# A change to a kernel

A Trainium2 kernel in Tile for eight cores. Each change is traced through the code before it is run; then its result is given, and at the end why.

## The inputs

From the reference program:

~~~python
kernel_name = 'mk_seq_preln_d1_jaxref_r8_f9361c'
~~~

The reference program's inputs, by name, type and shape, before any split over the cores:

~~~text
L0_attn_hidden_states: bfloat16 [4, 512, 512]
L0_attn_q_weight: bfloat16 [512, 512]
L0_attn_q_scale: bfloat16 [512]
L0_attn_k_weight: bfloat16 [128, 512]
L0_attn_k_scale: bfloat16 [128]
L0_attn_v_weight: bfloat16 [128, 512]
L0_attn_v_scale: bfloat16 [128]
L0_attn_o_weight: bfloat16 [512, 512]
L0_attn_o_scale: bfloat16 [512]
L0_ffn_w1: bfloat16 [1792, 512]
L0_ffn_mean_w1: bfloat16 [1792, 512]
L0_ffn_w2: bfloat16 [512, 1792]
L0_ffn_mean_w2: bfloat16 [512, 1792]
L0_ffn_w3: bfloat16 [1792, 512]
L0_ffn_mean_w3: bfloat16 [1792, 512]
~~~

## The kernel

This version passes the check below.

~~~python
from contextlib import ExitStack
import concourse.bass as bass
from concourse import masks, mybir
AX = ("core_a", "core_b", "hbm")
G8 = [list(range(8))]
F32 = mybir.dt.float32
BF = mybir.dt.bfloat16
F16 = mybir.dt.float16
ALU = mybir.AluOpType
ACT = mybir.ActivationFunctionType
X = mybir.AxisListType.X
HID = 512
INTER = 1792
SHI = INTER // 8
MSC = 256.0
TB = 2.0**50
def input_shard_spec():
    return {
        "L0_attn_hidden_states": (("core_a", "core_b"), None, None),
        "L0_attn_o_weight": (AX, None),
        "L0_attn_o_scale": (AX,),
        "L0_ffn_w1": (AX, None),
        "L0_ffn_mean_w1": (AX, None),
        "L0_ffn_w3": (AX, None),
        "L0_ffn_mean_w3": (AX, None),
        "L0_ffn_w2": (AX, None),
        "L0_ffn_mean_w2": (AX, None),
    }
def kernel(tc, ins, outs):
    nc = tc.nc
    out = outs[0]
    A = {k.replace("L0_attn_", "").replace("L0_ffn_", "f_"): v for k, v in ins.items()}
    ENG = mybir.EngineType
    with ExitStack() as es:
        const = es.enter_context(tc.sbuf_pool(name="const", bufs=1))
        wk2 = es.enter_context(tc.sbuf_pool(name="wk2", bufs=2))
        wkp = es.enter_context(tc.sbuf_pool(name="wkp", bufs=10))
        psx = es.enter_context(tc.psum_pool(name="psx", bufs=2))
        psm = es.enter_context(tc.psum_pool(name="psm", bufs=3))
        pss = es.enter_context(tc.psum_pool(name="pss", bufs=1))
        es.enter_context(tc.manual_schedule(engines={ENG.PE, ENG.Activation, ENG.DVE, ENG.Pool, ENG.SP}))
        x = A["hidden_states"]
        x_all = const.tile([128, 4, HID], BF, name="x_all")
        wn = const.tile([128, 6, HID], BF, name="wn")
        xv = x[0].rearrange("(t p) f -> p t f", p=128)
        qv = A["q_weight"][:, :].rearrange("(t p) f -> p t f", p=128)
        scb = const.tile([128, 8], BF, name="scb")
        nc.sync.dma_start(out=x_all[:, 0:2, :], in_=xv[:, 0:2, :])
        nc.scalar.dma_start(out=wn[:, 4, :], in_=A["k_weight"][:, :])
        nc.sync.dma_start(out=x_all[:, 2:4, :], in_=xv[:, 2:4, :])
        nc.sync.dma_start(out=wn[:, 0:2, :], in_=qv[:, 0:2, :])
        nc.scalar.dma_start(out=scb[:, 4:5], in_=A["k_scale"][:].rearrange("(p o) -> p o", o=1))
        nc.sync.dma_start(out=scb[:, 0:4], in_=A["q_scale"][:].rearrange("(t p) -> p t", p=128))
        nc.sync.dma_start(out=wn[:, 2:4, :], in_=qv[:, 2:4, :])
        fw = const.tile([112, 2, 2, HID], BF, name="fw")
        fm = const.tile([112, 2, 2, HID], BF, name="fm")
        for w, nm in ((0, "1"), (1, "3")):
            nc.sync.dma_start(out=fw[:, w, :, :], in_=A["f_w" + nm][:, :].rearrange("(c p) f -> p c f", p=112))
            nc.sync.dma_start(out=fm[:, w, :, :], in_=A["f_mean_w" + nm][:, :].rearrange("(c p) f -> p c f", p=112))
        fw2 = const.tile([128, 896], BF, name="fw2")
        fm2 = const.tile([128, 896], BF, name="fm2")
        nc.sync.dma_start(out=fw2[:], in_=A["f_w2"][:, :].rearrange("h (two f) -> (h two) f", two=2))
        nc.sync.dma_start(out=fm2[:], in_=A["f_mean_w2"][:, :].rearrange("h (two f) -> (h two) f", two=2))
        nc.sync.dma_start(out=wn[:, 5, :], in_=A["v_weight"][:, :])
        nc.sync.dma_start(out=scb[:, 5:6], in_=A["v_scale"][:].rearrange("(p o) -> p o", o=1))
        wo = const.tile([64, HID], BF, name="wo")
        nc.sync.dma_start(out=wo[:], in_=A["o_weight"][:, :])
        nc.sync.dma_start(out=scb[:64, 6:7], in_=A["o_scale"][:].rearrange("(p o) -> p o", o=1))
        wz = const.tile([128, 512], BF, name="wz")
        nc.vector.memset(wz[:].bitcast(F32), 0.0)
        half = const.tile([128, 1], F32, name="half")
        nc.vector.memset(half[:], -0.5)
        selq = const.tile([128, 2, 4, 4, 32], F16, name="selq")
        nc.vector.memset(selq[:].rearrange("p t r j s -> p (t r j s)").bitcast(F32), 0.0)
        selk = const.tile([128, 8, 32], F16, name="selk")
        nc.vector.memset(selk[:].rearrange("p g s -> p (g s)").bitcast(F32), 0.0)
        mpads = []
        for i in range(4):
            mp = const.tile([128, 4, 128], BF, name=f"mpad{i}")
            nc.vector.memset(mp[:].rearrange("p r s -> p (r s)").bitcast(F32), 0.0)
            mpads.append(mp)
        pid = nc.vector.partition_id()
        dume = const.tile([128, 1], F32, name="dume")
        nc.scalar.activation(out=dume[:], in_=half[:], func=ACT.Exp)
        id16 = const.tile([128, 128], F16, name="id16")
        masks.make_identity(nc, id16[:])
        WqT = const.tile([128, 2, 4, 4, 4, 32], F16, name="WqT")
        WkT = const.tile([128, 4, 8, 32], F16, name="WkT")
        nc.gpsimd.memset(WkT[:].rearrange("p k g s -> p (k g) s")[:, :, 16:32].bitcast(F32), 0.0)
        nc.gpsimd.memset(WqT[:].rearrange("p a k r j s -> p (a k r j) s")[:, :, 16:32].bitcast(F32), 0.0)
        idb = const.tile([128, 128], BF, name="idb")
        nc.vector.tensor_copy(out=idb[:], in_=id16[:])
        kb = const.tile([128, 1], F32, name="kb")
        idr = id16[:].rearrange("p (j s) -> p j s", s=32)
        nc.vector.tensor_reduce(out=kb[:], in_=idr[:, :, 16:17], axis=mybir.AxisListType.XY, op=ALU.add)
        nc.vector.tensor_scalar(out=kb[:], in0=kb[:], scalar1=MSC, scalar2=None, op0=ALU.mult)
        nc.vector.tensor_copy(out=selk[:, :, 0:16], in_=id16[:].rearrange("p (g s) -> p g s", s=16))
        for tp in range(2):
            for jl in range(2):
                nc.vector.tensor_copy(out=selq[:, tp, :, 2 * tp + jl, 0:16],
                                      in_=id16[:, jl * 64:(jl + 1) * 64].rearrange("p (r s) -> p r s", s=16))
        for i in range(6):
            wps = psx.tile([128, 512], F32, name="wps", tag="ex")
            nc.tensor.matmul(wps[:], lhsT=wz[:, 0:128], rhs=wz[:], start=True, stop=True)
        xnT = const.tile([128, 4, 512], F16, name="xnT")
        asum = const.tile([128, 8], F32, name="asum")
        cs = const.tile([128, 8], F32, name="cs")
        ch = const.tile([128, 8], F16, name="ch")
        WvT = const.tile([128, 4, 128], F16, name="WvT")
        def stats(xt, nm):
            st = wk2.tile([128, 6], F32, name="st" + nm)
            nc.vector.bn_stats(out=st[:], in_=xt)
            return st
        def rstd2(sts, nm):
            n = len(sts)
            mv = wk2.tile([128, n, 2], F32, name="mv" + nm)
            for i, st in enumerate(sts):
                nc.vector.bn_aggr(out=mv[:, i, :], in_=st[:])
            ve = wk2.tile([128, n], F32, name="ve" + nm)
            nc.vector.tensor_scalar(out=ve[:], in0=mv[:, :, 1], scalar1=1e-5, scalar2=None, op0=ALU.add)
            rs = wk2.tile([128, n], F32, name="rs" + nm)
            nc.gpsimd.tensor_tensor(out=rs[:], in0=ve[:], in1=half[:].to_broadcast([128, n]), op=ALU.pow)
            return mv, rs
        def wabs(t):
            src, n = (wn[:, t, :], 128) if t < 6 else (wo[:], 64)
            junk = wk2.tile([128, HID], BF, name="junk")
            nc.scalar.activation(out=junk[:n], in_=src, func=ACT.Abs, accum_out=asum[:n, t:t + 1])
        def wscale(lo, hi, n=128):
            nc.vector.scalar_tensor_tensor(out=cs[:n, lo:hi], in0=asum[:n, lo:hi], scalar=HID * 1e-8,
                                           in1=scb[:n, lo:hi], op0=ALU.max, op1=ALU.mult)
        idp = idb[:].rearrange("p (j r s) -> p r j s", j=2, r=4)
        def wtrans(t):
            if t == 4:
                tp = psx.tile([128, 4, 128], BF, name="wtp", tag="ex")
                for k in range(4):
                    nc.tensor.transpose(tp[:, k, :], wn[:, t, k * 128:(k + 1) * 128], idb[:])
                nc.scalar.activation(out=WkT[:].rearrange("p k g s -> p (k g) s")[:, :, 0:16],
                                     in_=tp[:].rearrange("p k (e s) -> p (k e) s", s=16), func=ACT.Sign)
            else:
                tp = psx.tile([128, 4, 4, 2, 16], F32, name="wtq", tag="ex")
                for k in range(4):
                    nc.tensor.matmul(tp[:, k], lhsT=wn[:, t, k * 128:(k + 1) * 128], rhs=idp, start=True, stop=True)
                j0 = 2 * (t % 2)
                nc.scalar.activation(out=WqT[:, t // 2].rearrange("p k r j s -> p (k r) j s")[:, :, j0:j0 + 2, 0:16],
                                     in_=tp[:].rearrange("p k r j s -> p (k r) j s"), func=ACT.Sign)
        sgs, Ds = {}, {}
        def wsg(t, dt):
            n = 128 if t < 6 else 64
            src = wn[:, t, :] if t < 6 else wo[:]
            wabs(t)
            sg = const.tile([128, HID], dt, name=f"sg{t}")
            nc.scalar.activation(out=sg[:n], in_=src, func=ACT.Sign)
            sgs[t] = sg
        def wD(t, dt):
            n = 128 if t < 6 else 64
            wscale(t, t + 1, n)
            D = const.tile([128, 128], dt, name=f"D{t}")
            idt = idb if dt == BF else id16
            nc.vector.tensor_scalar(out=D[:n, :n], in0=idt[:n, :n], scalar1=cs[:n, t:t + 1], scalar2=1.0 / HID,
                                    op0=ALU.mult, op1=ALU.mult)
            Ds[t] = D
        def wT(t, dst):
            n = 128 if t < 6 else 64
            tp = psm.tile([128, 4, n], F32, name=f"dtp{t}", tag="mx")
            for k in range(4):
                nc.tensor.matmul(tp[:, k, :], lhsT=sgs[t][:n, k * 128:(k + 1) * 128], rhs=Ds[t][:n, :n], start=True,
                                 stop=True)
            nc.scalar.copy(out=dst[:], in_=tp[:])
        cqk = const.tile([128, 2, 4], F32, name="cqk")
        ckp = const.tile([128, 2], F32, name="ckp")
        def kscale():
            wscale(4, 5)
            nc.vector.tensor_scalar(out=ch[:, 4:5], in0=cs[:, 4:5], scalar1=1.0 / HID, scalar2=None, op0=ALU.mult)
            ps = psm.tile([128, 2], F32, name="ckps", tag="mx")
            for a in range(2):
                nc.tensor.matmul(ps[:, a:a + 1], lhsT=selk[:, 4 * a:4 * a + 4, :].rearrange("p g s -> p (g s)"),
                                 rhs=ch[:, 4:5], start=True, stop=True)
            nc.vector.tensor_copy(out=ckp[:], in_=ps[:])
        def qsc_a(a):
            wscale(2 * a, 2 * a + 2)
            nc.vector.tensor_scalar(out=ch[:, 2 * a:2 * a + 2], in0=cs[:, 2 * a:2 * a + 2], scalar1=1.0 / HID, scalar2=None,
                                    op0=ALU.mult)
        def qsc_b(a):
            ps = psm.tile([128, 4], F32, name="cqps", tag="mx")
            for r in range(4):
                for tp in range(2):
                    nc.tensor.matmul(ps[:, r:r + 1], lhsT=selq[:, tp, r].rearrange("p j s -> p (j s)"),
                                     rhs=ch[:, 2 * a + tp:2 * a + tp + 1], start=tp == 0, stop=tp == 1)
            nc.vector.tensor_scalar(out=cqk[:, a, :], in0=ps[:], scalar1=0.25, scalar2=ckp[:, a:a + 1],
                                    op0=ALU.mult, op1=ALU.mult)
        def xnorm(t, mv, rs, i):
            xn = wk2.tile([128, HID], F16, name="xn")
            nc.vector.tensor_scalar(out=xn[:], in0=x_all[:, t, :], scalar1=mv[:, i, 0:1], scalar2=rs[:, i:i + 1],
                                    op0=ALU.subtract, op1=ALU.mult)
            return xn
        def xtrans(t, xn):
            tp = psm.tile([128, 4, 128], F16, name="tp", tag="mx")
            for k in range(4):
                nc.tensor.transpose(tp[:, k, :], xn[:, k * 128:(k + 1) * 128], id16[:])
            return tp
        def xevac(t, tp, act):
            dst = xnT[:, :, t * 128:(t + 1) * 128]
            if act:
                nc.scalar.copy(out=dst, in_=tp[:])
            else:
                nc.vector.tensor_copy(out=dst, in_=tp[:])
        KT = const.tile([128, 2, 512], F16, name="KT")
        KTm = const.tile([128, 2, 4, 512], F16, name="KTm")
        for a in range(2):
            nc.gpsimd.memset(KTm[:, a].rearrange("p j k -> p (j k)").bitcast(F32), 0.0)
        JO = (2, 3, 0, 1)
        def kproj(a, h, pool, tag):
            ps = pool.tile([128, 256], F32, name="kps", tag=tag)
            c = slice(h * 256, (h + 1) * 256)
            for k in range(4):
                nc.tensor.matmul(ps[:], lhsT=WkT[:, k, 4 * a:4 * a + 4, :].rearrange("p j s -> p (j s)"),
                                 rhs=xnT[:, k, c], start=k == 0, stop=k == 3)
            return ps
        def kevac0(h, ps):
            c = slice(h * 256, (h + 1) * 256)
            for j in JO:
                g = slice(32 * j, 32 * j + 32)
                if h == 0:
                    nc.scalar.activation(out=KTm[g, 0, j, c], in_=ps[g, :], func=ACT.Identity, bias=kb[g])
                else:
                    nc.vector.tensor_scalar(out=KTm[g, 0, j, c], in0=ps[g, :], scalar1=kb[g], scalar2=None, op0=ALU.add)
        kt1 = const.tile([128, 512], F16, name="kt1")
        def kevac1(h, ps):
            nc.scalar.activation(out=kt1[:, h * 256:(h + 1) * 256], in_=ps[:], func=ACT.Identity, bias=kb[:])
        def kmask1():
            for j in JO:
                g = slice(32 * j, 32 * j + 32)
                nc.gpsimd.tensor_copy(out=KTm[g, 1, j, :], in_=kt1[g, :])
        QT = const.tile([128, 2, 4, 256], F16, name="QT")
        xo = const.tile([128, 4, 256], F16, name="xo")
        def qproj(a, r, pool, tag):
            ps = pool.tile([128, 256], F32, name="qps", tag=tag)
            for k in range(4):
                nc.tensor.matmul(ps[:], lhsT=WqT[:, a, k, r].rearrange("p j s -> p (j s)"), rhs=xo[:, k, :],
                                 start=k == 0, stop=k == 3)
            nc.scalar.activation(out=QT[:, a, r, :], in_=ps[:], func=ACT.Copy, scale=cqk[:, a, r:r + 1])
        V = const.tile([128, 4, 8, 17], BF, name="V")
        vps = {}
        def vproj(pool, tag, ts):
            if ts[0] == 0:
                vpt = pool.tile([128, 4, 128], F32, name="vps", tag=tag)
                vps[0] = vpt
            ps = vps[0]
            for t in ts:
                for k in range(4):
                    nc.tensor.matmul(ps[:, t, :], lhsT=xnT[:, k, t * 128:(t + 1) * 128], rhs=WvT[:, k, :],
                                     start=k == 0, stop=k == 3)
            if ts[-1] == 3:
                nc.scalar.copy(out=V[:, :, :, 0:16], in_=ps[:].rearrange("p t (g d) -> p t g d", d=16))
        def warm(n):
            for i in range(n):
                wps = psm.tile([128, 512], F32, name="wps2", tag="mx")
                nc.tensor.matmul(wps[:], lhsT=wz[:, 0:128], rhs=wz[:], start=True, stop=True)
        wabs(4)
        wtrans(4)
        warm(2)
        s0 = stats(x_all[:, 0, :], "a")
        s1 = stats(x_all[:, 1, :], "b")
        mv0, rs0 = rstd2([s0, s1], "a")
        s2 = stats(x_all[:, 2, :], "a")
        s3 = stats(x_all[:, 3, :], "b")
        mv1, rs1 = rstd2([s2, s3], "a")
        wtrans(0)
        warm(2)
        wabs(0)
        wabs(1)
        xn0 = xnorm(0, mv0, rs0, 0)
        xn1 = xnorm(1, mv0, rs0, 1)
        tp0 = xtrans(0, xn0)
        tp1 = xtrans(1, xn1)
        xevac(0, tp0, True)
        xevac(1, tp1, True)
        wtrans(1)
        kscale()
        xn2 = xnorm(2, mv1, rs1, 0)
        xn3 = xnorm(3, mv1, rs1, 1)
        tp2 = xtrans(2, xn2)
        tp3 = xtrans(3, xn3)
        xevac(2, tp2, False)
        xevac(3, tp3, True)
        k0 = kproj(0, 0, psx, "ex")
        k1 = kproj(0, 1, psm, "mx")
        wtrans(2)
        nc.vector.tensor_copy(out=xo[:], in_=xnT[:, :, bass.ds((pid % 2) * 256, 256)])
        qsc_a(0)
        kevac0(1, k1)
        kevac0(0, k0)
        qsc_b(0)
        qproj(0, 0, psm, "mx")
        qproj(0, 1, psm, "mx")
        wabs(2)
        W13 = const.tile([128, 8, INTER], BF, name="W13")
        W2 = const.tile([128, 8, 14, 64], BF, name="W2")
        Wo = const.tile([128, 8, 4, 64], BF, name="Wo")
        sW13 = const.tile([128, 8, SHI], BF, name="sW13")
        sW2 = const.tile([128, 14, 64], BF, name="sW2")
        sWo = const.tile([128, 4, 64], BF, name="sWo")
        every = const.tile([128, 8, 4], F32, name="every")
        d = const.tile([112, 2, 2, HID], BF, name="d")
        d2 = const.tile([128, 896], BF, name="d2")
        co = const.tile([128, 4], F32, name="co")
        sd = const.tile([112, 2, 2, HID], BF, name="sd")
        sd2 = const.tile([128, 896], BF, name="sd2")
        nco = const.tile([128, 4], F32, name="nco")
        flat = lambda ap: ap.rearrange("p c f -> p (c f)")
        ones = const.tile([128, 128], F32, name="ones")
        nc.gpsimd.memset(ones[:], 1.0)
        part = const.tile([128, 4], F32, name="part")
        nc.gpsimd.memset(part[:], 0.0)
        nc.gpsimd.memset(V[:, :, :, 16:17], 1.0)
        def fp_d(w):
            a, b, o, t = (fw[:, w], fm[:, w], d[:, w], sd[:, w]) if w < 2 else (fw2[:], fm2[:], d2[:], sd2[:])
            nc.gpsimd.tensor_tensor(out=o, in0=a, in1=b, op=ALU.subtract)
            nc.gpsimd.tensor_scalar(out=t, in0=o, scalar1=TB, scalar2=TB, op0=ALU.mult, op1=ALU.mult)
        for w in range(3):
            fp_d(w)
        pidg = nc.gpsimd.partition_id()
        x_own = const.tile([128, 2, HID], BF, name="x_own")
        def xown():
            nc.gpsimd.tensor_copy(out=x_own[:], in_=x_all[:, bass.ds((pidg % 2) * 2, 2), :])
        def fp_abs(w):
            jf = wk2.tile([128, 1024], BF, name="junkf")
            if w < 2:
                nc.scalar.activation(out=jf[:112, :], in_=flat(d[:, w]), func=ACT.Abs, accum_out=part[:112, w:w + 1])
            else:
                nc.scalar.activation(out=jf[:, :896], in_=d2[:], func=ACT.Abs, accum_out=part[:, 2:3])
        def fp_x():
            with tc.collective(replica_groups=G8, shared_outs=[every[:]], sems=1) as cc:
                (s0,) = cc.sems
                inc = cc.remote_dma_broadcast_einops(every[:], part[:], remote_sem=s0, repeat="R p f -> S p R f")
                cc.wait_inc(s0, inc, acquire=[every[:]])
        def fp_coef():
            tot = const.tile([128, 4], F32, name="tot")
            nc.vector.tensor_reduce(out=tot[:], in_=every[:].rearrange("p r f -> p f r"), axis=X, op=ALU.add)
            cps = psm.tile([128, 4], F32, name="cps", tag="mx")
            nc.tensor.matmul(cps[:], lhsT=ones[:], rhs=tot[:], start=True, stop=True)
            nc.vector.tensor_scalar(out=co[:], in0=cps[:], scalar1=1.0 / (HID * INTER), scalar2=None, op0=ALU.mult)
            nc.vector.tensor_scalar(out=nco[:], in0=co[:], scalar1=-1.0, scalar2=None, op0=ALU.mult)
        def fp_mix(w):
            n = 112 if w < 2 else 128
            t, b = (flat(sd[:, w]), flat(fm[:, w])) if w < 2 else (sd2[:], fm2[:])
            nc.vector.tensor_scalar(out=t, in0=t, scalar1=co[:n, w:w + 1], scalar2=nco[:n, w:w + 1], op0=ALU.min,
                                    op1=ALU.max)
            nc.gpsimd.tensor_tensor(out=t, in0=t, in1=b, op=ALU.add)
        def fp_w(w, b):
            tp = psm.tile([128, 2, SHI], BF, name="ftp", tag="mx")
            for kl in range(2):
                k = 2 * b + kl
                for c in range(2):
                    nc.tensor.transpose(tp[:, kl, c * 112:(c + 1) * 112], sd[:, w, c, k * 128:(k + 1) * 128],
                                        idb[:112, :112])
            nc.scalar.copy(out=sW13[:, w * 4 + 2 * b:w * 4 + 2 * b + 2, :], in_=tp[:])
        def fp_w2(lo, hi):
            tp = psm.tile([128, hi - lo, 128], BF, name="ftp2", tag="mx")
            for c in range(lo, hi):
                nc.tensor.transpose(tp[:, c - lo, :], sd2[:, c * 128:(c + 1) * 128], idb[:])
            nc.scalar.activation(out=sW2[:].rearrange("p (two c) h -> p two c h", two=2)[:, :, lo:hi, :],
                                 in_=tp[:].rearrange("p c (h two) -> p two c h", two=2), func=ACT.Copy, scale=0.5)
        def fp_gather():
            with tc.collective(replica_groups=G8, shared_outs=[W13[:], W2[:], Wo[:]], sems=3) as cc:
                s0, s1, s2 = cc.sems
                i2 = cc.remote_dma_broadcast_einops(Wo[:].rearrange("p r k h -> p r (k h)"),
                                                    sWo[:].rearrange("p k h -> p (k h)"), remote_sem=s2,
                                                    repeat="R p f -> S p R f")
                i0 = cc.remote_dma_broadcast_einops(W13[:], sW13[:], remote_sem=s0, repeat="R p k i -> S p k (R i)")
                i1 = cc.remote_dma_broadcast_einops(W2[:].rearrange("p r t h -> p r (t h)"),
                                                    sW2[:].rearrange("p t h -> p (t h)"), remote_sem=s1,
                                                    repeat="R p f -> S p R f")
                cc.wait_inc(s2, i2, acquire=[Wo[:]])
                cc.wait_inc(s0, i0, acquire=[W13[:]])
                cc.wait_inc(s1, i1, acquire=[W2[:]])
        Q2 = {}
        units = [(0, 0), (0, 1), (1, 0), (1, 1)]
        MX = 5
        def M(step):
            qt, a = units[step // 8]
            i = step % 4
            r = (step % 8) // 4 * 2 + i // 2
            jp = 1 - i % 2
            mp = mpads[qt * 2 + a]
            if step < MX:
                ps2 = psx.tile([128, 2, 512], F32, name="mps2", tag="ex")
            for jl in range(2):
                j = 2 * jp + jl
                if step < MX:
                    ps = ps2[:, jl, :]
                else:
                    ps1 = psm.tile([128, 512], F32, name="mps", tag="mx")
                    ps = ps1[:]
                if False:
                    g = slice(32 * j, 32 * j + 16)
                    nc.tensor.matmul(ps, lhsT=QT[g, a, r, qt * 128:(qt + 1) * 128], rhs=KTm[g, a, j, :], start=True, stop=True)
                else:
                    nc.tensor.matmul(ps, lhsT=QT[:, a, r, qt * 128:(qt + 1) * 128], rhs=KTm[:, a, j, :], start=True,
                                     stop=True)
                if step >= MX:
                    nc.vector.tensor_reduce(out=mp[:, r, 32 * j + 16:32 * j + 17], in_=ps, axis=X, op=ALU.max,
                                            negate=True)
            if step < MX:
                mo = mp[:, r, :].rearrange("p (j s) -> p j s", s=32)[:, 2 * jp:2 * jp + 2, 16]
                nc.vector.tensor_reduce(out=mo, in_=ps2[:], axis=X, op=ALU.max, negate=True)
        def T(hu):
            qt, a = units[hu // 2]
            rh = hu % 2
            mp = mpads[qt * 2 + a]
            mst = psx.tile([128, 2, 128], BF, name="mst", tag="ex")
            for rl in range(2):
                nc.tensor.transpose(mst[:, rl, :], mp[:, 2 * rh + rl, :], idb[:])
            q2 = wk2.tile([128, 2, 128], F16, name="q2")
            nc.vector.scalar_tensor_tensor(out=q2[:], in0=mst[:], scalar=1.0 / MSC,
                                           in1=QT[:, a, 2 * rh:2 * rh + 2, qt * 128:(qt + 1) * 128], op0=ALU.mult,
                                           op1=ALU.add)
            Q2[hu] = q2
        attn, PT, PVt = {}, {}, {}
        def E(e):
            hu = e // 4
            a = units[hu // 2][1]
            ktp, jp = e % 4 // 2, e % 2
            q2 = Q2[hu]
            ps = psx.tile([128, 2, 2, 256], F32, name="sps", tag="ex")
            for ktl in range(2):
                for jl in range(2):
                    j, kt = 2 * jp + jl, 2 * ktp + ktl
                    if False:
                        g = slice(32 * j, 32 * j + 17)
                        nc.tensor.matmul(ps[:, jl, ktl, :], lhsT=KTm[g, a, j, kt * 128:(kt + 1) * 128], rhs=q2[g],
                                         start=True, stop=True)
                    else:
                        nc.tensor.matmul(ps[:, jl, ktl, :], lhsT=KTm[:, a, j, kt * 128:(kt + 1) * 128], rhs=q2[:],
                                         start=True, stop=True)
            p = wkp.tile([128, 2, 2, 2, 128], BF, name="p")
            nc.scalar.activation(out=p[:], in_=ps[:].rearrange("p j k (r q) -> p j k r q", r=2), func=ACT.Exp)
            PT[hu, jp, ktp] = p
        def PV(hu, j):
            a = units[hu // 2][1]
            jp, jl = j // 2, j % 2
            if j == 0:
                pvn = pss.tile([128, 8, 17], F32, name="pv", tag="pv")
                PVt[hu] = pvn
            pv = PVt[hu]
            for rl in range(2):
                for kt in range(4):
                    nc.tensor.matmul(pv[:, j * 2 + rl, :], lhsT=PT[hu, jp, kt // 2][:, jl, kt % 2, rl, :],
                                     rhs=V[:, kt, 4 * a + j, :], start=kt == 0, stop=kt == 3)
        def norm(hu):
            qt, a = units[hu // 2]
            rh = hu % 2
            if qt not in attn:
                atn = wk2.tile([128, HID], BF, name="attn")
                attn[qt] = atn
            at, pv = attn[qt], PVt[hu]
            rec = wk2.tile([128, 8, 1], F32, name="rec")
            nc.vector.reciprocal(out=rec[:], in_=pv[:, :, 16:17])
            ov = at[:, a * 256:a * 256 + 256].rearrange("p (j r d) -> p j r d", r=4, d=16)[:, :, 2 * rh:2 * rh + 2, :]
            nc.vector.tensor_tensor(out=ov, in0=pv[:, :, 0:16].rearrange("p (j r) d -> p j r d", r=2),
                                    in1=rec[:].rearrange("p (j r) o -> p j r o", r=2).to_broadcast([128, 4, 2, 16]),
                                    op=ALU.mult)
        X1, HT, GG, AT, YP = {}, {}, {}, {}, {}
        def tail_a(qt, ks):
            at = attn[qt]
            if ks[0] == 0:
                atn = wk2.tile([128, 4, 128], BF, name="atT")
                AT[qt] = atn
            tp = psm.tile([128, len(ks), 128], BF, name="ttp", tag="mx")
            for i, k in enumerate(ks):
                nc.tensor.transpose(tp[:, i, :], at[:, k * 128:(k + 1) * 128], idb[:])
            nc.scalar.copy(out=AT[qt][:, ks[0]:ks[-1] + 1, :], in_=tp[:])
        def tail_y(qt, ks):
            if ks[0] == 0:
                ypt = psm.tile([128, 8, 64], F32, name="yp", tag="mx")
                YP[qt] = ypt
                nc.tensor.matmul(ypt[:].rearrange("p r h -> p (r h)"), lhsT=idb[:], rhs=x_own[:, qt, :], start=True,
                                 stop=False)
            for k in ks:
                nc.tensor.matmul(YP[qt][:], lhsT=AT[qt][:, k, :], rhs=Wo[:, :, k, :], start=False, stop=k == 3)
        def tail_b(qt):
            yp = YP[qt][:].rearrange("p r h -> p (r h)")
            mv, rs = rstd2([stats(yp, "c")], "c")
            x1 = wk2.tile([128, HID], F32, name="x1")
            nc.scalar.copy(out=x1[:], in_=yp)
            X1[qt] = x1
            return mv, rs
        def tail_c(qt, mv, rs):
            h = wk2.tile([128, HID], BF, name="h")
            nc.vector.tensor_scalar(out=h[:], in0=X1[qt][:], scalar1=mv[:, 0, 0:1], scalar2=rs[:, 0:1],
                                    op0=ALU.subtract, op1=ALU.mult)
            tp = psm.tile([128, 4, 128], BF, name="ttp", tag="mx")
            for k in range(4):
                nc.tensor.transpose(tp[:, k, :], h[:, k * 128:(k + 1) * 128], idb[:])
            hT = wk2.tile([128, 4, 128], BF, name="hT")
            nc.scalar.copy(out=hT[:], in_=tp[:])
            HT[qt] = hT
            G = wk2.tile([128, 14, 128], BF, name="G")
            GG[qt] = G
        def ffn(qt, m):
            hT, G = HT[qt], GG[qt]
            ps = psm.tile([128, 2, 2, 128], F32, name="gu", tag="mx")
            for w in range(2):
                for ml in range(2):
                    it = 2 * m + ml
                    for k in range(4):
                        nc.tensor.matmul(ps[:, w, ml, :], lhsT=W13[:, w * 4 + k, it * 128:(it + 1) * 128],
                                         rhs=hT[:, k, :], start=k == 0, stop=k == 3)
            th = wk2.tile([128, 2, 128], BF, name="th")
            nc.scalar.activation(out=th[:], in_=ps[:, 0], func=ACT.Tanh, scale=0.5)
            sg = wk2.tile([128, 2, 128], F32, name="sgt")
            nc.vector.scalar_tensor_tensor(out=sg[:], in0=th[:], scalar=1.0, in1=ps[:, 0], op0=ALU.add, op1=ALU.mult)
            nc.vector.tensor_tensor(out=G[:, 2 * m:2 * m + 2, :], in0=sg[:], in1=ps[:, 1], op=ALU.mult)
        FO = {}
        def fin_mm(its):
            if its[0] == 0:
                fon = psm.tile([128, 8, 64], F32, name="fo", tag="mx")
                FO[0] = fon
            for it in its:
                nc.tensor.matmul(FO[0][:], lhsT=GG[0][:, it, :], rhs=W2[:, :, it, :], start=it == 0, stop=it == 13)
        of = out[:, :, :].rearrange("b (hf qt q) f -> qt q (b hf) f", hf=2, qt=2)
        def send(qt, o, c0, n):
            oal = const.tile([128, 8, n], BF, name=f"oall{qt}_{c0}")
            with tc.collective(replica_groups=G8, shared_outs=[oal[:]], sems=1) as cc:
                (s0,) = cc.sems
                inc = cc.remote_dma_broadcast_einops(oal[:], o[:], remote_sem=s0, repeat="R p f -> S p R f")
                cc.wait_inc(s0, inc, acquire=[oal[:]])
            nc.sync.dma_start(out=of[qt, :, :, c0:c0 + n], in_=oal[:])
        def fin_out():
            o = const.tile([128, HID], BF, name="o0")
            nc.vector.tensor_tensor(out=o[:], in0=FO[0][:].rearrange("p r h -> p (r h)"), in1=X1[0][:], op=ALU.add)
            send(0, o, 0, HID)
        def fin_parts(parts):
            c0 = 0
            for n in parts:
                fo = psm.tile([128, n // 64, 64], F32, name="foh", tag="mx")
                for it in range(14):
                    nc.tensor.matmul(fo[:], lhsT=GG[1][:, it, :], rhs=W2[:, c0 // 64:(c0 + n) // 64, it, :], start=it == 0,
                                     stop=it == 13)
                o = const.tile([128, n], BF, name=f"oh{c0}")
                nc.vector.tensor_tensor(out=o[:], in0=fo[:].rearrange("p r h -> p (r h)"),
                                        in1=X1[1][:, c0:c0 + n], op=ALU.add)
                send(1, o, c0, n)
                c0 += n
        rest, mr = {}, {}
        LAG = 6
        F = {}
        def at_step(st, *fs):
            F.setdefault(st, []).extend(fs)
        def stash(dct, key, fn):
            dct[key] = fn()
        def k1p(h):
            kevac1(h, kproj(1, h, psm, "mx"))
        at_step(0, lambda: qproj(0, 2, psm, "mx"), lambda: wtrans(3), lambda: wabs(3))
        at_step(1, lambda: qproj(0, 3, psm, "mx"), lambda: qsc_a(1), lambda: k1p(0), lambda: fp_abs(0))
        at_step(2, lambda: k1p(1), lambda: fp_abs(1), lambda: qsc_b(1), kmask1, xown)
        at_step(3, lambda: qproj(1, 0, psm, "mx"), lambda: fp_abs(2), fp_x)
        at_step(4, lambda: qproj(1, 1, psm, "mx"), lambda: wsg(5, F16))
        at_step(5, lambda: wD(5, F16), lambda: wT(5, WvT))
        at_step(6, lambda: vproj(psm, "mx", (0, 1)))
        at_step(7, lambda: vproj(psm, "mx", (2, 3)))
        at_step(8, lambda: qproj(1, 2, psm, "mx"), fp_coef)
        at_step(9, lambda: qproj(1, 3, psm, "mx"), lambda: fp_mix(0))
        at_step(10, lambda: wsg(6, BF), lambda: fp_mix(1))
        at_step(11, lambda: wD(6, BF), lambda: fp_mix(2))
        at_step(12, lambda: fp_w(0, 0))
        at_step(13, lambda: fp_w(0, 1))
        at_step(14, lambda: fp_w(1, 0))
        at_step(15, lambda: fp_w(1, 1))
        at_step(16, lambda: wT(6, sWo))
        at_step(17, lambda: fp_w2(0, 4))
        at_step(18, lambda: fp_w2(4, 7), fp_gather)
        for hu in range(8):
            o = 4 * hu + LAG
            at_step(o + 4, lambda hu=hu: PV(hu, 0), lambda hu=hu: PV(hu, 1))
            at_step(o + 5, lambda hu=hu: PV(hu, 2), lambda hu=hu: PV(hu, 3))
            at_step(o + 6, lambda hu=hu: norm(hu))
        at_step(25, lambda: tail_a(0, (0, 1, 2, 3)))
        at_step(26, lambda: tail_y(0, (0, 1)))
        at_step(27, lambda: tail_y(0, (2, 3)), lambda: stash(mr, 0, lambda: tail_b(0)))
        at_step(29, lambda: tail_c(0, *mr[0]))
        at_step(32, lambda: ffn(0, 0), lambda: ffn(0, 1))
        at_step(34, lambda: ffn(0, 2))
        at_step(35, lambda: ffn(0, 3))
        at_step(37, lambda: ffn(0, 4))
        at_step(38, lambda: tail_a(1, (0, 1)), lambda: tail_y(1, (0, 1)))
        at_step(39, lambda: ffn(0, 5), lambda: ffn(0, 6))
        at_step(42, lambda: fin_mm(range(0, 2)), lambda: tail_a(1, (2, 3)), lambda: fin_mm(range(2, 4)),
                lambda: tail_y(1, (2, 3)),
                lambda: stash(mr, 1, lambda: tail_b(1)),
                lambda: fin_mm(range(4, 14)), lambda: tail_c(1, *mr[1]), lambda: fin_out())
        for m in range(7):
            at_step(46, lambda m=m: ffn(1, m))
        at_step(47, lambda: fin_parts((256, 256)))
        for st in range(48):
            if st < 32:
                M(st)
            if 0 <= st - LAG < 32:
                E(st - LAG)
            if st % 4 == 0 and 4 <= st <= 32:
                T(st // 4 - 1)
            for f in F.get(st, []):
                f()
~~~

## The check

Each version is built for the chip and then run in the instruction-level simulator with its race detector on. The run must end, and the outputs must be finite and agree with the reference within bounds. A version can fail by a data race, a semaphore race, a deadlock, NaN or inf, wrong values, a read of memory that it has not written, or a refusal by the build. The simulator fills memory that was never written with NaN and refuses most reads of bytes that still belong to an earlier tile. Tile gives a tile its slot at its first write; tiles of one tag take their slots in the order in which the code first writes them, while other ready work may be reordered; a deadlock over slots is found when the kernel is built. The race detector takes semaphore waits and drains, with what follows from them, as order. Queue order serves between TensorE's matmuls and transposes, except in the row-tile case below; on another engine it does not order a compute instruction's write after an earlier compute instruction's read, whatever the distance. It also counts as data races, when nothing orders them, two engines on one PSUM bank and 32-partition quadrant, reads included; two matmuls from different row tiles of one tiling mode into one bank and quadrant; and two Pool instructions in which different Q7 cores both read or both write the same 16 partitions, the cores being counted from each operand's start partition. A wait on an engine's compute instruction covers its earlier compute instructions. Most reads of SBUF or PSUM bytes last written under another tensor's name are refused, padding included.

## Change 1, to the kernel above

~~~diff
--- before.py
+++ after.py
@@ -36,7 +36,8 @@
         wk2 = es.enter_context(tc.sbuf_pool(name="wk2", bufs=2))
         wkp = es.enter_context(tc.sbuf_pool(name="wkp", bufs=10))
         psx = es.enter_context(tc.psum_pool(name="psx", bufs=2))
-        psm = es.enter_context(tc.psum_pool(name="psm", bufs=3))
+        pmm = es.enter_context(tc.psum_pool(name="pmm", bufs=2))
+        psm = es.enter_context(tc.psum_pool(name="psm", bufs=1))
         pss = es.enter_context(tc.psum_pool(name="pss", bufs=1))
         es.enter_context(tc.manual_schedule(engines={ENG.PE, ENG.Activation, ENG.DVE, ENG.Pool, ENG.SP}))
         x = A["hidden_states"]
@@ -194,7 +195,7 @@
                                     op0=ALU.subtract, op1=ALU.mult)
             return xn
         def xtrans(t, xn):
-            tp = psm.tile([128, 4, 128], F16, name="tp", tag="mx")
+            tp = pmm.tile([128, 4, 128], F16, name="tp", tag="mm")
             for k in range(4):
                 nc.tensor.transpose(tp[:, k, :], xn[:, k * 128:(k + 1) * 128], id16[:])
             return tp
@@ -292,7 +293,7 @@
         kevac0(0, k0)
         qsc_b(0)
         qproj(0, 0, psm, "mx")
-        qproj(0, 1, psm, "mx")
+        qproj(0, 1, psx, "ex")
         wabs(2)
         W13 = const.tile([128, 8, INTER], BF, name="W13")
         W2 = const.tile([128, 8, 14, 64], BF, name="W2")
@@ -334,9 +335,10 @@
                 (s0,) = cc.sems
                 inc = cc.remote_dma_broadcast_einops(every[:], part[:], remote_sem=s0, repeat="R p f -> S p R f")
                 cc.wait_inc(s0, inc, acquire=[every[:]])
+        tot = const.tile([128, 4], F32, name="tot")
+        def fp_tot():
+            nc.vector.tensor_reduce(out=tot[:], in_=every[:].rearrange("p r f -> p f r"), axis=X, op=ALU.add)
         def fp_coef():
-            tot = const.tile([128, 4], F32, name="tot")
-            nc.vector.tensor_reduce(out=tot[:], in_=every[:].rearrange("p r f -> p f r"), axis=X, op=ALU.add)
             cps = psm.tile([128, 4], F32, name="cps", tag="mx")
             nc.tensor.matmul(cps[:], lhsT=ones[:], rhs=tot[:], start=True, stop=True)
             nc.vector.tensor_scalar(out=co[:], in0=cps[:], scalar1=1.0 / (HID * INTER), scalar2=None, op0=ALU.mult)
@@ -376,34 +378,23 @@
                 cc.wait_inc(s1, i1, acquire=[W2[:]])
         Q2 = {}
         units = [(0, 0), (0, 1), (1, 0), (1, 1)]
-        MX = 5
         def M(step):
             qt, a = units[step // 8]
             i = step % 4
             r = (step % 8) // 4 * 2 + i // 2
             jp = 1 - i % 2
             mp = mpads[qt * 2 + a]
-            if step < MX:
-                ps2 = psx.tile([128, 2, 512], F32, name="mps2", tag="ex")
             for jl in range(2):
                 j = 2 * jp + jl
-                if step < MX:
-                    ps = ps2[:, jl, :]
-                else:
-                    ps1 = psm.tile([128, 512], F32, name="mps", tag="mx")
-                    ps = ps1[:]
+                ps = pmm.tile([128, 512], F32, name="mps", tag="mm")
                 if False:
                     g = slice(32 * j, 32 * j + 16)
-                    nc.tensor.matmul(ps, lhsT=QT[g, a, r, qt * 128:(qt + 1) * 128], rhs=KTm[g, a, j, :], start=True, stop=True)
+                    nc.tensor.matmul(ps[:], lhsT=QT[g, a, r, qt * 128:(qt + 1) * 128], rhs=KTm[g, a, j, :], start=True,
+                                     stop=True)
                 else:
-                    nc.tensor.matmul(ps, lhsT=QT[:, a, r, qt * 128:(qt + 1) * 128], rhs=KTm[:, a, j, :], start=True,
+                    nc.tensor.matmul(ps[:], lhsT=QT[:, a, r, qt * 128:(qt + 1) * 128], rhs=KTm[:, a, j, :], start=True,
                                      stop=True)
-                if step >= MX:
-                    nc.vector.tensor_reduce(out=mp[:, r, 32 * j + 16:32 * j + 17], in_=ps, axis=X, op=ALU.max,
-                                            negate=True)
-            if step < MX:
-                mo = mp[:, r, :].rearrange("p (j s) -> p j s", s=32)[:, 2 * jp:2 * jp + 2, 16]
-                nc.vector.tensor_reduce(out=mo, in_=ps2[:], axis=X, op=ALU.max, negate=True)
+                nc.vector.tensor_reduce(out=mp[:, r, 32 * j + 16:32 * j + 17], in_=ps[:], axis=X, op=ALU.max, negate=True)
         def T(hu):
             qt, a = units[hu // 2]
             rh = hu % 2
@@ -466,7 +457,7 @@
             if ks[0] == 0:
                 atn = wk2.tile([128, 4, 128], BF, name="atT")
                 AT[qt] = atn
-            tp = psm.tile([128, len(ks), 128], BF, name="ttp", tag="mx")
+            tp = (pmm if qt else psm).tile([128, len(ks), 128], BF, name="ttp", tag="mm" if qt else "mx")
             for i, k in enumerate(ks):
                 nc.tensor.transpose(tp[:, i, :], at[:, k * 128:(k + 1) * 128], idb[:])
             nc.scalar.copy(out=AT[qt][:, ks[0]:ks[-1] + 1, :], in_=tp[:])
@@ -499,7 +490,7 @@
             GG[qt] = G
         def ffn(qt, m):
             hT, G = HT[qt], GG[qt]
-            ps = psm.tile([128, 2, 2, 128], F32, name="gu", tag="mx")
+            ps = pmm.tile([128, 2, 2, 128], F32, name="gu", tag="mm")
             for w in range(2):
                 for ml in range(2):
                     it = 2 * m + ml
@@ -514,7 +505,7 @@
         FO = {}
         def fin_mm(its):
             if its[0] == 0:
-                fon = psm.tile([128, 8, 64], F32, name="fo", tag="mx")
+                fon = pss.tile([128, 8, 64], F32, name="fo", tag="pv")
                 FO[0] = fon
             for it in its:
                 nc.tensor.matmul(FO[0][:], lhsT=GG[0][:, it, :], rhs=W2[:, :, it, :], start=it == 0, stop=it == 13)
@@ -533,7 +524,7 @@
         def fin_parts(parts):
             c0 = 0
             for n in parts:
-                fo = psm.tile([128, n // 64, 64], F32, name="foh", tag="mx")
+                fo = pmm.tile([128, n // 64, 64], F32, name="foh", tag="mm")
                 for it in range(14):
                     nc.tensor.matmul(fo[:], lhsT=GG[1][:, it, :], rhs=W2[:, c0 // 64:(c0 + n) // 64, it, :], start=it == 0,
                                      stop=it == 13)
@@ -552,24 +543,25 @@
         def k1p(h):
             kevac1(h, kproj(1, h, psm, "mx"))
         at_step(0, lambda: qproj(0, 2, psm, "mx"), lambda: wtrans(3), lambda: wabs(3))
-        at_step(1, lambda: qproj(0, 3, psm, "mx"), lambda: qsc_a(1), lambda: k1p(0), lambda: fp_abs(0))
-        at_step(2, lambda: k1p(1), lambda: fp_abs(1), lambda: qsc_b(1), kmask1, xown)
-        at_step(3, lambda: qproj(1, 0, psm, "mx"), lambda: fp_abs(2), fp_x)
+        at_step(1, lambda: qproj(0, 3, psx, "ex"), lambda: qsc_a(1), lambda: k1p(0), lambda: fp_abs(0))
+        at_step(2, lambda: k1p(1), lambda: qsc_b(1), lambda: fp_abs(1), kmask1, xown)
+        at_step(3, lambda: qproj(1, 0, psx, "ex"), lambda: fp_abs(2), fp_x)
         at_step(4, lambda: qproj(1, 1, psm, "mx"), lambda: wsg(5, F16))
-        at_step(5, lambda: wD(5, F16), lambda: wT(5, WvT))
-        at_step(6, lambda: vproj(psm, "mx", (0, 1)))
-        at_step(7, lambda: vproj(psm, "mx", (2, 3)))
-        at_step(8, lambda: qproj(1, 2, psm, "mx"), fp_coef)
-        at_step(9, lambda: qproj(1, 3, psm, "mx"), lambda: fp_mix(0))
-        at_step(10, lambda: wsg(6, BF), lambda: fp_mix(1))
-        at_step(11, lambda: wD(6, BF), lambda: fp_mix(2))
-        at_step(12, lambda: fp_w(0, 0))
-        at_step(13, lambda: fp_w(0, 1))
-        at_step(14, lambda: fp_w(1, 0))
-        at_step(15, lambda: fp_w(1, 1))
-        at_step(16, lambda: wT(6, sWo))
-        at_step(17, lambda: fp_w2(0, 4))
-        at_step(18, lambda: fp_w2(4, 7), fp_gather)
+        at_step(5, lambda: qproj(1, 2, psm, "mx"))
+        at_step(6, lambda: qproj(1, 3, psm, "mx"), lambda: wD(5, F16))
+        at_step(7, lambda: wT(5, WvT))
+        at_step(8, lambda: vproj(psm, "mx", (0, 1)), fp_tot)
+        at_step(9, lambda: vproj(psm, "mx", (2, 3)))
+        at_step(10, fp_coef, lambda: fp_mix(0))
+        at_step(11, lambda: wsg(6, BF), lambda: fp_mix(1))
+        at_step(12, lambda: fp_mix(2))
+        at_step(13, lambda: fp_w(0, 0), lambda: wD(6, BF))
+        at_step(14, lambda: fp_w(0, 1))
+        at_step(15, lambda: wT(6, sWo))
+        at_step(16, lambda: fp_w(1, 0))
+        at_step(17, lambda: fp_w(1, 1))
+        at_step(18, lambda: fp_w2(0, 4))
+        at_step(19, lambda: fp_w2(4, 7), fp_gather)
         for hu in range(8):
             o = 4 * hu + LAG
             at_step(o + 4, lambda hu=hu: PV(hu, 0), lambda hu=hu: PV(hu, 1))
~~~

### Trace

**Step 1. The hunks.**
1. Pools: `psm` drops from 3 bufs to 1, and a new pool `pmm` has 2.
2. `xtrans`: tile `tp` moves to `pmm` tag "mm".
3. `qproj(0, 1)` moves to `psx` tag "ex".
4. `tot` is allocated outside; the reduce becomes `fp_tot`, and `fp_coef` keeps the rest.
5. `M`: the paired two-bank `mps2` form is gone; every step uses two one-bank `pmm` tiles and two reduces.
6. `tail_a`: `pmm` for qt=1, `psm` for qt=0.
7. `ffn`: `gu` goes to `pmm`.
8. `fin_mm`: `fo` goes to `pss` tag "pv".
9. `fin_parts`: `foh` goes to `pmm`.
10. The step table for steps 1 to 19 is reordered.

**Step 2. Banks.** In `psx` the largest "ex" tile is `sps`, [2,2,256] fp32 = 4096 B, so 2 banks x 2 = 4. `pmm`: `mps`, `gu` and `foh` (n=256, 1024 B) are at most 2048 B, so 2 banks. `psm`: `vps`, `dtp5` and `yp` are 2048 B, so 1. `pss`: `pv` is 544 B and `fo` 2048 B, so 1. The total is 8, the whole of PSUM.

**Step 3. One "mx" slot before the loop.** Does any `psm` tile stay live over the next one's first write? The order is `wps2` x2, `wps2` x2, `ckps`, `k1`, `cqps`, then `qps` for (0,0). The `wps2` tiles have no reader, and successive ones are matmuls on one queue, where writes land in issue order. `ckps` is read at once into `ckp`. `k1` lives until `kevac0(1, k1)`; between them stand `wtrans(2)` (in `psx`), the `xo` copy and `qsc_a(0)`, none taking `psm`. `cqps` comes after that evacuation. No overlap.

**Step 4. The new "mm" slots before the loop.** `tp0` and `tp1` fill both, `xevac` reads both on ACT, then `tp2` and `tp3` follow. `xevac(2)` is on DVE and `xevac(3)` on ACT, both in code before `M(0)`. ACT reaches `xevac(0)` after `wabs(0)`, `wabs(1)`, which need only DMA data. No cycle.

**Step 5. `psx` with the added users.** `k0` takes one "ex" slot, `wtrans(2)` the other, and `kevac0(0, k0)` on ACT frees the first before `qproj(0, 1, psx)`. At step 0 `wtrans(3)`, at step 1 `qproj(0,3)`, at step 3 `qproj(1,0)` are each evacuated by their own ACT instruction right after their matmuls. `mst` from step 4 and `sps` from step 6 are also consumed by the instruction that follows. No "ex" tile is held over two later ones.

**Step 6. `M` by hand.** Step 0: qt=0, a=0, r=0, jp=1, so j=2,3; the tiles use both "mm" slots, each `tensor_reduce` writing columns 80 and 112 of `mp[:, 0]`. Step 1: j=0,1, columns 16 and 48; each matmul waits for the reduce of two tiles back, which is earlier on DVE. Step 4: r=2, needing `QT[:,0,2]` from step 0. Step 6: r=3, from step 1. Step 8: a=1, r=0, from step 3; step 10, r=1, from step 4; step 12, r=2, now from step 5; step 14, r=3, now from step 6. Step 31 is qt=1, a=1, r=3, columns 16 and 48. The four columns per r are those that the old paired form wrote. The reduce reads fp32 PSUM, one input, and writes bf16 to SBUF, which is legal for DVE.

**Step 7. "mx" in steps 0 to 9.** Step 0 `qps` is ACT-read; step 1 `kps` is read by `kevac1`; step 2 `kps`, then `cqps`, read by DVE into `cqk`. Could ACT be blocked ahead of `kevac1(1)`? `fp_abs(0)` precedes it and waits only for `fp_d(0)` on Pool and its DMAs. `fp_abs(1)` now follows `qsc_b`, with no tie to it. `qproj(1,0)` at step 3 reads `cqk[:, 1]` written at step 2. Steps 4, 5, 6 are single `qps` tiles, step 7 is `dtp5`. The held tile is `vps`: written at step 8, read by ACT at step 9. Between are `fp_tot` (no PSUM), `M(9)` in `pmm`, `E(3)` in `psx`. Nothing asks for "mx".

**Step 8. Data order of the moved work.** `wsg(5)` step 4, `wD(5)` step 6, `wT(5)` step 7 writes `WvT`, `vproj` steps 8 and 9 read it. `PV(0, 0)` is at step 4*0+6+4 = 10, after V is copied at step 9. The ones column of V is memset before the loop. That margin is one step but sound.

**Step 9. The split `tot`.** `every` is filled by `fp_x` at step 3 with a wait that acquires it; `fp_tot` reduces at step 8, `fp_coef` at step 10 reads the same tile `tot`. `co` and `nco` precede `fp_mix(0)` in the same step. Does the DVE wait for `every` hold up another core's send? The send needs `part`, from ACT after Pool's `fp_d`, with `kmask1` and `xown` ahead on Pool; none needs a DVE instruction of step 8 or later.

**Step 10. Steps 10 to 19.** `fp_mix` 0, 1, 2 at 10, 11, 12; `fp_w(0,*)` 13 and 14, `fp_w(1,*)` 16 and 17, `fp_w2` 18 and 19. `wsg(6)` 11, `wD(6)` 13, `wT(6, sWo)` 15. All parts of `sW13`, `sW2`, `sWo` are traced before `fp_gather` at 19. First readers are `tail_y(0)` at 26 for `Wo` and `ffn` at 32. Each "mx" tile is ACT- or DVE-read before the next. `wT(6)` uses K=64 rows, but its slot's neighbours are separated by an evacuation, so row tiles do not meet.

**Step 11. The long-held `yp`.** For qt=0 it is written at 26 and read at 27; `tail_a(0)` used "mx" at 25, `tail_c(0)` at 29. For qt=1 it opens at step 38 and is read by `tail_b(1)` in step 42. Between: `ffn(0,5)`, `ffn(0,6)` in `pmm`, `PV` in `pss`, `fo` in `pss`, `tail_a(1,(2,3))` in `pmm`. A `psm` request there would deadlock; none is made, since `"mm" if qt else "mx"` sends qt=1 away. `tail_c(1)` takes "mx" after `tail_b(1)`.

**Step 12. `fo` in the "pv" slot.** The last `pv` is hu=7: PV at 38 and 39, `norm(7)` at 40. `fo` starts at 42, accumulates in pieces with `start` only at it=0, alone in its bank, and is read by `fin_out`. No later "pv" tile exists.

**Step 13. The end.** `ffn(1, m)` uses the two "mm" slots, each freed by the DVE multiply into G. The two `foh` tiles get one slot each. `MX` has no remaining user.

**Step 14. Weighing.** The riskiest change is `yp` of qt=1 held in the only "mx" slot from step 38 to 42; the `tail_a` tag line closes it, with `fo` moved to "pv". No unordered access or unwritten read appeared. The forecast is a pass.

Verdict before the run: it passes the check (chance of passing: 92 in 100).

### Result

The version passed the check.

## Why change 1 passed

A near version deadlocked:

~~~text
concourse.bass_interp.DeadlockException: Deadlock detected!
Tile ttp_1506 (needed by I-1507, InstMatmult from kernel.py::462) is waiting for a slot of tag 'mx' of pool 'psm' (bufs=1); all of that tag's slots are held by yp_1436.
If the tiles on a line above must be live at the same time, raise bufs= for their tag or give some of them another tag.
Core 0, ins I-1508, InstMatmult from kernel.py::462 deadlocked waiting for instruction I-1507, InstMatmult from kernel.py::462 to start in instruction I-1508
Core 0, ins I-1509, InstTensorCopy from kernel.py::463 deadlocked waiting for instruction I-1507, InstMatmult from kernel.py::462 to complete in instruction I-1509
[cut]
~~~

From that version to this one:

~~~diff
--- before.py
+++ after.py
@@ -458,5 +458,5 @@
                 atn = wk2.tile([128, 4, 128], BF, name="atT")
                 AT[qt] = atn
-            tp = psm.tile([128, len(ks), 128], BF, name="ttp", tag="mx")
+            tp = (pmm if qt else psm).tile([128, len(ks), 128], BF, name="ttp", tag="mm" if qt else "mx")
             for i, k in enumerate(ks):
                 nc.tensor.transpose(tp[:, i, :], at[:, k * 128:(k + 1) * 128], idb[:])
~~~

With `psm` cut to one buffer, any "mx" tile held across other steps blocks the next request for "mx". The longest hold is `yp` for qt=1. `tail_y(1, (0, 1))` writes it at step 38, its last matmul is in `tail_y(1, (2, 3))` at step 42, and only `tail_b(1)` reads it after that. Between the two, `tail_a(1, (2, 3))` needs a transpose tile.

In the near version that tile came from `psm.tile([128, len(ks), 128], BF, name="ttp", tag="mx")`. The message names exactly this: `ttp_1506` waits for 'mx' of 'psm' (bufs=1), held by `yp_1436`. The cycle is closed by data. `yp` cannot finish without `AT[1]` chunks 2 and 3, and those come from the `ttp` transposes.

In this version `(pmm if qt else psm)`, with its tag "mm", puts the qt=1 tile in `pmm`, where `gu` tiles are released by their DVE and ACT readers. With qt=0, all four chunks are transposed at step 25, before `yp` opens at step 26, so "mx" serves there. The former `bufs=3` had protected the same sequence.

The rule comes from the message and from the check: tiles live together need separate slots.

The trace in hindsight. The forecast was right. Step 11 decided it: it names the hold from step 38 to 42, the request inside it, and the line that sends qt=1 to `pmm`. Step 12 closes the companion move of `fo` to "pv". Steps 3 and 7 recount correctly: beside the two `yp` tiles of step 11, `k1` and `vps` are the "mx" tiles held across calls, and nothing between takes "mx". The bank sum in step 2 is 4 + 2 + 1 + 1 = 8.

Step 10's order, "`wsg(6)` 11, `wD(6)` 13, `wT(6, sWo)` 15", agrees with the step table, and `fp_gather` at 19 comes after all of it. 

The pass settles the slot and race doubts on the simulator; no chip run is shown.

To carry over. When a PSUM tag is cut to one buffer, list each tile whose accumulation is split over several steps and check that no tile of that tag is first written in between, above all one whose data the accumulation needs.
